# A change to a kernel

A Trainium2 kernel in raw Bass. Each change is traced through the code before it is run; then its result is given, and at the end why.

## The inputs

From the reference program:

~~~python
kernel_name = 'mk_xattn_ffn_d1_seqx_r2_4e2d91'
~~~

The reference program's inputs, by name, type and shape:

~~~text
x: float32 [8, 512, 2048]
ctx_4096: float32 [8, 512, 2048]
L0_xattn_Wt: float32 [512, 512]
L0_xattn_Wp: float32 [512, 512]
L0_xattn_Wg: float32 [512, 512]
L0_xattn_Wz: float32 [512, 64]
L0_xattn_gn_w: float32 [512]
L0_xattn_gn_b: float32 [512]
L0_ffn_up: float32 [16, 128, 512]
L0_ffn_down: float32 [16, 512, 128]
L0_ffn_perm: int32 [2048]
~~~

## The kernel

This version passes the check below. Parts that the changes do not touch are left out, as marked.

~~~python
from collections import Counter, defaultdict
from contextlib import ExitStack
import concourse.bass as bass
from concourse import mybir
F32 = mybir.dt.float32
F32R = mybir.dt.float32r
I32 = mybir.dt.int32
U32 = mybir.dt.uint32
ALU = mybir.AluOpType
ACT = mybir.ActivationFunctionType
AXIS = mybir.AxisListType
B = 8
C = 512
D = 2048
P = 128
NT = C // P
W = 512
NQ = D // W
ND = D // P
NM = 4
EPS = 1e-5
NRAW = 3
NFB = 6
TURN = [(15.9, 19.0, 22.3, 25.5)] + [(10.2, 15.0, 19.6, 24.2)] * 6
SBT = 5
UPS = (0, 2, 3)
S_EARLY = ([(-1 + 0.2 * dt, 0.5 + 0.2 * dt) for dt in range(4)],
           [(2.0, 2.5), (2.25, 2.75), (3.0, 3.25), (3.5, 3.75)])
S_LOAD = (-7.5, -6, -4.5, -2.8, -1, 3.2, 4.8, 6.8)
S_LATE = {4: 2.55, 5: 2.8, 6: 3.3, 7: 4.4}
def units(i):
    if i == 0:
        return []
    half = [8 * (i % 2) + h for h in range(8)]
    if i == 1:
        return [(h, [0]) for h in half]
    ws = [(h, [i - 2, i - 1]) for h in half]
    if i == B - 1:
# ... lines 39 to 41 left out
        ws += [(h, [i]) for h in range(ND) if h not in other[4:]]
    return ws
class Counts:
    def __init__(self):
        self.n = Counter()
        self.at = {}
    def up(self, signal, *key, sem=None, by=1):
        sem = sem or signal
        assert (signal, *key) not in self.at, (signal, key)
        self.n[sem] += by
        self.at[(signal, *key)] = (sem, self.n[sem])
        return (sem, self.n[sem])
    def dma(self, signal, *key, sem=None, count=1):
        return self.up(signal, *key, sem=sem, by=16 * count)
def plan():
    n = Counts()
    at, order, free, slot = n.at, [], {}, {}
# ... lines 59 to 61 left out
    def put(t, stage, *a):
        tasks.append((t, len(tasks), stage, a))
    def take(*buffers):
        return [t for k in buffers for t in held.pop(k, [])]
    def give(token, *buffers):
        for k in buffers:
            held[k].append(token)
    def ring(what, size):
        k = nxt[what] % size
        nxt[what] += 1
        return k
    def banks(k):
        return ("PP", k, 0), ("PP", k, 1)
    def parts(i):
        return (1, 2) if i == 0 or i % 2 else (2, 1)
    def s_half(i, dt):
        k = (dt + 2 * (i == 1)) % 4
        return ("R", 0 if k < 2 else parts(i)[0], k % 2)
    def y_unit(i, q):
        u, v = parts(i)
        return u if q % 2 else v
    def load_s(i, j):
        k = slot["s", i, j] = ring("raw", NRAW)
        free["s", i, j] = take(("raw", k))
        n.dma("s", i, j, sem=f"raw{k}", count=2)
        order.append(("load_s", i, j))
    def s_hi(i, dt):
        free["shi", i, dt] = take(s_half(i, dt))
        slot["half", i, dt] = s_half(i, dt)[1:]
        give(n.up("shi", i, dt), ("raw", slot["s", i, dt // 2]))
        order.append(("s_hi", i, dt))
    def s_lo(i, dt):
        give(n.up("slo", i, dt), ("raw", slot["s", i, dt // 2]))
        order.append(("s_lo", i, dt))
    def s_mm(i, dt, c1):
        if dt == 0:
            free["sb", i, c1] = take(("PP", c1 // 2, c1 % 2))
        t = n.up("smm", i, dt, c1)
        if c1 == NT - 1:
            give(t, s_half(i, dt))
        order.append(("s_mm", i, dt, c1))
    def load_x(i, ct):
        free["x", i, ct] = take(("X", ct))
        n.dma("x", i, ct, sem=f"xin{ct}")
        order.append(("load_x", i, ct))
    def bn_x(i, ct, q):
        n.up("bn1", i, ct, q)
        order.append(("bn_x", i, ct, q))
    def aggr_x(i):
        for ct in range(NT):
            n.up("mv1", i, ct)
        free["nmu", i] = take(("nmu",))
        n.up("nmu", i)
        order.append(("aggr_x", i))
    def root_x(i):
        free["rs1", i] = take(("rs1",))
        n.up("ve1", i)
        n.up("rs1", i)
        order.append(("root_x", i))
    def load_c(i, q):
        k = slot["c", i, q] = ring("raw", NRAW)
        free["c", i, q] = take(("raw", k))
        n.dma("c", i, q, sem=f"raw{k}")
        order.append(("load_c", i, q))
    def y_hi(i, q):
        u = slot["y", i, q] = y_unit(i, q)
        free["yhi", i, q] = take(("R", u, 0), ("R", u, 1))
        give(n.up("yhi", i, q), ("raw", slot["c", i, q]))
        order.append(("y_hi", i, q))
    def y_lo(i, q):
        give(n.up("ylo", i, q), ("raw", slot["c", i, q]))
        order.append(("y_lo", i, q))
    def add_c(i, q, ct):
        give(n.up("xc", i, q, ct), ("raw", slot["c", i, q]))
        order.append(("add_c", i, q, ct))
    def sum_c(i):
        free["scol", i] = take(("scol",))
        n.up("sst", i, 0)
        n.up("sst", i, 1)
        order.append(("sum_c", i))
    def store_sum(i):
        give(n.dma("vs", i), ("scol",))
        order.append(("store_sum", i))
    def spread_sum(i):
        free["sb", i] = take(("FB", SBT))
        n.dma("sb", i, sem="sbt")
        order.append(("spread_sum", i))
    def s_fix(i, c1):
        t = n.up("sfix", i, c1)
        if c1 == NT - 1:
            give(t, ("FB", SBT), ("nmu",))
        order.append(("s_fix", i, c1))
    def s_evh(i, c1):
        if c1 == 0:
            free["sev", i] = take(("R", 0, 0), ("R", 0, 1))
        t = n.up("sevh", i, c1)
        give(t, ("PP", c1 // 2, c1 % 2))
        order.append(("s_evh", i, c1))
    def s_evl(i, c1):
        t = n.up("sevl", i, c1)
        give(t, ("PP", c1 // 2, c1 % 2))
        if c1 == NT - 1:
            give(t, ("rs1",))
        order.append(("s_evl", i, c1))
    def y_mm(i, q, ot):
        free["y", i, q, ot] = take(("PP", 2 + ot // 2, ot % 2))
        t = n.up("ymm", i, q, ot)
        if ot == NT - 1:
            give(t, ("R", slot["y", i, q], 0), ("R", slot["y", i, q], 1))
        order.append(("y_mm", i, q, ot))
    def y_ev(i, q, pr):
        free["z", i, q, pr] = take(("Z", q, 2 * pr), ("Z", q, 2 * pr + 1))
        give(n.up("yev", i, q, pr), *banks(2 + pr))
        order.append(("y_ev", i, q, pr))
    def bn_y(i, q, ot):
        n.up("bny", i, q, ot)
        order.append(("bn_y", i, q, ot))
    def aggr_y(i):
        free["mvy", i] = take(("mvy",))
        for ot in range(NT + 1):
            n.up("mvy", i, ot)
        order.append(("aggr_y", i))
    def load_wph(i):
        free["wphl", i] = take(("HX",))
        n.dma("wphl", i)
        order.append(("load_wph", i))
    def load_wpl(i):
        u = parts(i)[1]
        free["wpll", i] = take(("R", u, 0), ("R", u, 1))
        n.dma("wpll", i)
        order.append(("load_wpl", i))
    def load_wg(i):
        k = slot["wg", i] = ring("raw", NRAW)
        free["wg", i] = take(("raw", k))
        n.dma("wg", i, sem=f"raw{k}")
        order.append(("load_wg", i))
    def v_mm(i, ot):
        free["v", i, ot] = take(("PP", ot // 2, ot % 2))
        t = n.up("vmm", i, ot)
        if ot == NT - 1:
            u = parts(i)[1]
            give(t, ("HX",), ("R", 0, 0), ("R", 0, 1))
            give(t, *([("R", u, 0), ("R", u, 1)] if i else [("G", 0), ("G", 1)]))
        order.append(("v_mm", i, ot))
    def v_att(i, ot):
        if ot == 0:
            free["att", i] = take(("att",))
        t = n.up("att", i, ot)
        give(t, ("PP", ot // 2, ot % 2))
        if ot == NT - 1:
            give(t, ("raw", slot["wg", i]))
        order.append(("v_att", i, ot))
    def g_bank(i):
        return (3, 1) if i == 0 else (1, 1)
    def g_mean_mm(i):
        free["gm", i] = take(("PP", *g_bank(i)))
        give(n.up("gmm", i, 0), ("att",))
        order.append(("g_mean_mm", i))
    def g_mean(i):
        for what in ("gm", "diff", "square", "sum", "att"):
            t = n.up("gst", i, what)
        order.append(("g_mean", i))
    def g_var_mm(i):
        n.up("gmm", i, 1)
        order.append(("g_var_mm", i))
    def g_var_a(i):
        give(n.up("gst", i, "va"), ("PP", *g_bank(i)))
        n.up("gst", i, "vaa")
        order.append(("g_var_a", i))
    def g_root(i):
        n.up("gpw", i, 0)
        n.up("gpw", i, 1)
        order.append(("g_root", i))
    def g_var_b(i):
        free["A", i] = take(("A",))
        free["bc", i] = take(("bc",))
        for what in ("r", "A", "mA", "bc"):
            n.up("gst", i, what)
        order.append(("g_var_b", i))
    def mean_x1(i):
        free["nm1", i] = take(("nm1",))
        t = [n.up("nm1", i, k) for k in range(2)]
        give(t[0], ("mvy",))
        give(t[1], ("scol",))
        order.append(("mean_x1", i))
    def x1_piece(i, ct, hf):
        t = n.up("x1", i, ct, hf)
        give(t, ("X", ct))
        if (ct, hf) == (NT - 1, 1):
            give(t, ("A",))
        order.append(("x1_piece", i, ct, hf))
    def square_x1(i, ct, hf):
        k = 2 * ct + hf
        if k == 0:
            free["sq", i] = take(("sq",))
        if i < B - 1:
            free["sqj", i, k] = take(*banks(2 + k % 2))
        t = n.up("sq", i, ct, hf)
        if i < B - 1:
            give(t, *banks(2 + k % 2))
        order.append(("square_x1", i, ct, hf))
    def sum_sq(i):
        free["vr", i] = take(("vr",))
        give(n.up("vr", i), ("sq",))
        order.append(("sum_sq", i))
    def root_x1(i):
        free["sd", i] = take(("sd",))
        for k in range(3):
            t = n.up("rs2", i, k)
            if k == 0:
                give(t, ("vr",))
        order.append(("root_x1", i))
    def shift_x1(i):
        free["nm2", i] = take(("nm2",))
        n.up("nm2", i)
        t = n.up("mb", i)
        give(t, ("bc",), ("nm1",))
        order.append(("shift_x1", i))
    def store_sd(i):
        give(n.dma("vq", i, count=8), ("sd",))
        order.append(("store_sd", i))
    def spread_sd(i):
        free["sm", i] = take(("SM", i % 2))
        n.dma("sdmb", i, sem=f"sdmb{i % 2}")
        order.append(("spread_sd", i))
    def xln2(i, ct):
        t = n.up("xln2", i, ct)
        if ct == NT - 1:
            give(t, ("nm2",))
        order.append(("xln2", i, ct))
    def turn(i, q, ct):
        if ct == 0:
            if i < B - 1:
                fb, sm = [("FB", k) for k in range(4)], [("SM", k) for k in range(2)]
                slot["tb", i, q] = sm if i == 0 and q % 2 else fb
            else:
                slot["tb", i, q] = [("raw", ring("raw", NRAW))]
            free["tb", i, q] = take(*slot["tb", i, q])
        t = n.up("tr", i, q, ct)
        give(t, ("Z", q, ct))
        order.append(("turn", i, q, ct))
    def store_x(i, q):
        give(n.dma("xg", i, q, sem=f"xg{q}", count=4), *slot["tb", i, q])
        order.append(("store_x", i, q))
    def raw_w(h):
        k = 2 * (h % 2) if h > 7 else 4
        return [("FB", k), ("FB", k + 1)]
    def load_raw(h):
        k = h % 2
        free["rw", h] = take(*raw_w(h))
        n.dma("rw", h, sem=f"rw{k}", count=2)
        order.append(("load_raw", h))
    def w_hi(h):
        k = h % 2
        free["wsp", h] = take(("WW", k, 0), ("WW", k, 1))
        give(n.up("whi", h), *raw_w(h))
        order.append(("w_hi", h))
    def w_lo(h):
        give(n.up("wlo", h), *raw_w(h))
        order.append(("w_lo", h))
    def keep_w(h):
        give(n.dma("wk", h, sem=f"wk{h % 2}"), ("WW", h % 2, 0), ("WW", h % 2, 1))
        order.append(("keep_w", h))
    def load_w(w, h, j):
        k = w % 2
        free["w", w, j] = take(("WW", k, j))
        n.dma("w", w, j, sem=f"w{k}{j}")
        order.append(("load_w", w, h, j))
    def gather(f, b, h):
        k = f % NFB
        free["g", f] = take(("FB", k))
        n.dma("g", f, sem=f"fb{k}")
        order.append(("gather", f, b, h))
    def g_hi(f, b):
        free["ghi", f] = take(("G", f % 2))
        n.up("ghi", f)
        order.append(("g_hi", f, b))
    def g_lo(f, b):
        n.up("glo", f)
        order.append(("g_lo", f, b))
    def resid(f, b):
        n.up("rmul", f)
        give(n.up("radd", f), ("SM", b % 2))
        order.append(("resid", f, b))
    def up_mm(f, p, k, w):
        slot["up", f, p] = k
        free["up", f, p] = take(*banks(k))
        t = n.up("up", f, p)
        give(t, ("WW", w % 2, 0))
        if p:
            give(t, ("G", f % 2))
        order.append(("up_mm", f, p, w))
    def gelu(f, p, kk, i):
        s = kk % 3
        buf = ("HX",) if s == 2 else ("R", parts(i)[0], s)
        slot["h", f, p] = buf
        free["h", f, p] = take(buf)
        n.up("hhi", f, p)
        n.up("gelu", f, p)
        order.append(("gelu", f, p))
    def h_lo(f, p):
        give(n.up("hlo", f, p), *banks(slot["up", f, p]))
        order.append(("h_lo", f, p))
    def dn_mm(f, p, w):
        if p == 0:
            free["dn", f] = take(("PP", 1, f % 2))
        t = n.up("dn", f, p)
        give(t, slot["h", f, p], ("WW", w % 2, 1))
        order.append(("dn_mm", f, p, w))
    def add_r(f):
        give(n.up("rr", f), ("PP", 1, f % 2))
        order.append(("add_r", f))
    def scatter(f, b, h):
        k = f % NFB
        give(n.dma("sc", f, sem=f"sc{k}"), ("FB", k))
        order.append(("scatter", f, b, h))
    def constants():
        n.up("half", 0)
        n.up("half", 1)
        for k in range(3):
            n.up("avg", k)
        n.up("bd0")
        order.append(("constants",))
    def load_setup():
        n.dma("wt")
        for g in range(2 * NT):
            n.dma("wz", g)
        for what in ("perm", "gw", "gb"):
            n.dma(what)
        order.append(("load_setup",))
    def load_wp():
        k = slot["wp"] = ring("raw", NRAW)
        free["wp"] = take(("raw", k))
        n.dma("wp", sem=f"raw{k}")
        order.append(("load_wp",))
    def wp_hi():
        give(n.up("wph"), ("raw", slot["wp"]))
        order.append(("wp_hi",))
    def wp_lo():
        give(n.up("wpl"), ("raw", slot["wp"]))
        order.append(("wp_lo",))
    def keep_wp():
        give(n.dma("wpk", count=2), ("HX",), ("G", 0), ("G", 1))
        order.append(("keep_wp",))
    def fold_mm():
        for pr in range(2):
            t = n.up("wc", pr)
        for q in range(NQ):
            for ct in range(NT):
                give(t, ("Z", q, ct))
        order.append(("fold_mm",))
    def fold_hi(pr):
        n.up("wch", pr)
        order.append(("fold_hi", pr))
    def fold_lo(pr):
        give(n.up("wcl", pr), *banks(2 + pr))
        order.append(("fold_lo", pr))
    put(-20, constants)
    put(-1.5, load_setup)
    put(5.2, load_wp)
    put(8.0, wp_hi)
    put(8.1, wp_lo)
    put(9.5, keep_wp)
    put(4.5, fold_mm)
    for pr in range(2):
        put(5.5 + 0.1 * pr, fold_hi, pr)
        put(5.7 + 0.1 * pr, fold_lo, pr)
    split = [(16 + 2 * k, h) for k, h in enumerate((10, 11, 12, 13, 14, 15, 8, 9))]
    split += [(88.3 + 2.9 * k, h) for k, h in enumerate((2, 3, 4, 5, 6, 7, 0, 1))]
    for t, h in split:
        put(t, load_raw, h)
        lag = 2.4 if h > 7 else 1.6
        put(t + lag, w_hi, h)
        put(t + lag + 0.2, w_lo, h)
        put(t + lag + 1.6, keep_w, h)
    base = [0, 36, 88] + [88 + 68 * k for k in range(1, B - 2)]
    f = 0
    w = 0
    w_used = {}
    kept = []
    for i in range(B):
        s0 = base[i]
        y0, v0, f0 = s0 + 16, s0 + 32, s0 + 36
        first = i == 0
        for j in range(8):
            put(s0 + (S_LOAD[j] if i > 1 else 0.3 if (i, j) == (1, 2) else 2 * j - (5 if i or j else 10)), load_s, i, j)
        for dt in range(ND):
            t = s0 + (dt - 2.6 if i < 2 else dt - 4.4 if dt < 4 else S_LATE.get(dt, dt - 2.6))
            put(t, s_hi, i, dt)
            put(t + 0.2, s_lo, i, dt)
            for c1 in range(NT):
                put(s0 + (dt + 0.25 * c1 if i < 2 or dt > 3 else S_EARLY[c1 // 2][dt][c1 % 2]), s_mm, i, dt, c1)
        for q in range(NQ):
            for ct in range(NT):
                t = s0 + 2.2 + 3.3 * ct + 0.8 * q if i == 2 else s0 + (4 * q + ct) * 0.85 + 0.9
                t = 11.9 + 1.2 * q + 0.29 * ct if first else s0 + 9.3 + 1.6 * ct + 0.4 * q if i == 1 else t
                put(t, bn_x, i, ct, q)
        if first:
            for ct in range(NT):
                put(3 + 2 * ct, load_x, i, ct)
        put(y0 + 2, aggr_x, i)
        put(y0 + 2.1, root_x, i)
        late = 1.0 if i == 1 else 0
        for q, t in enumerate((s0 + 9, s0 + 11, s0 + 13, y0 + 1.5 + late)):
            put(t, load_c, i, q)
        put(y0 + 2.5 + late, load_wg, i)
        for q, t in enumerate((y0 - 3, y0 + 0.4, y0 + 4.3, y0 + 8.3)):
            put(t, y_hi, i, q)
            put(t + 0.2, y_lo, i, q)
        for q, t in enumerate((y0 - 1, y0 + 1.2, y0 + 2.6, y0 + 4.6)):
            for ct in range(NT):
                put(t + 0.25 * ct + late, add_c, i, q, ct)
        put(y0 + 5.8 + late, sum_c, i)
        put(y0 + 5.9 + late, store_sum, i)
        put(y0 + 7.6 + late, spread_sum, i)
        for c1 in range(NT):
            put(y0 + 12.3 + 0.7 * c1, s_fix, i, c1)
            put(y0 + 12.5 + 0.7 * c1, s_evh, i, c1)
            put(y0 + 12.9 + 0.7 * c1, s_evl, i, c1)
        for q in range(NQ):
            for ot in range(NT):
                put(y0 + 4 * q + ot, y_mm, i, q, ot)
            for pr in range(2):
                t = y0 + 4 * q + 2 * pr + 2
                put(t, y_ev, i, q, pr)
                for e in range(2):
                    put(t + 0.6 + 0.5 * e, bn_y, i, q, 2 * pr + e)
        if i:
            put(y0 + 1, load_wph, i)
            put(y0 + 12.1, load_wpl, i)
        for ot in range(NT):
            put(v0 + ot + (0.5 if i and ot == NT - 1 else 0), v_mm, i, ot)
            put(v0 + ot + (1.4 if i and ot == NT - 1 else 0.95), v_att, i, ot)
        put(v0 + 3.4, aggr_y, i)
        put(f0 + 1.2, g_mean_mm, i)
        put(f0 + 1.25, g_mean, i)
        put(f0 + 2.3, g_var_mm, i)
        put(f0 + 2.35, g_var_a, i)
        put(f0 + 2.4, g_root, i)
        put(f0 + (3.9 if first else 4.97), g_var_b, i)
        last = i == B - 1
        for k in range(8):
            ct, hf = k // 2, k % 2
            t = f0 + 5 + 0.8 * k if first else f0 + 6.97 + (2 * (k // 2) + 0.02 * hf if i == 1 else 2 * k)
            put(t, x1_piece, i, ct, hf)
            put(t + 0.9 if first or last else base[i + 1] + 0.9 + 0.55 * k, square_x1, i, ct, hf)
            if hf and not last:
                put(base[2] + 3.3 * ct if i == 1 else t + 0.1, load_x, i + 1, ct)
        put(f0 + (4.1 if first else 5.1), mean_x1, i)
        e = f0 + 12 if first else f0 + 22.4 if last else base[i + 1] + 5.4
        put(e, sum_sq, i)
        put(e + 0.1, root_x1, i)
        put(e + 0.9, shift_x1, i)
        put(e + 1.2, store_sd, i)
        put(f0 + 33 if last else f0 + 29.5 if i == 0 else e + 5, spread_sd, i)
        for ct in range(NT):
            put(e + 1.1 + (0.6 if first else 0.9) * ct, xln2, i, ct)
        for q in range(NQ):
            t = base[i + 1] + TURN[i][q] if not last else e + 5.2 + 2 * q
            for ct in range(NT):
                put(t + 0.25 * ct, turn, i, q, ct)
            put(t + 1, store_x, i, q)
        ws = units(i)
        gs = [(b, h, x) for x, (h, bs) in enumerate(ws) for b in bs]
        end = len(gs)
        for g, (b, h, x) in enumerate(gs):
            lead = f0 + 2 * g
            put(max(lead - 4.85, v0 - 3 if g == 0 else v0 - 1), gather, f, b, h)
            put(lead - (2.3 if g else 3.0), g_hi, f, b)
            put(lead - (2.1 if g else 2.8), g_lo, f, b)
            put(lead - 0.8, resid, f, b)
            for p in range(2):
                kk = 2 * g + p
                left = 2 * end - kk
                tu = f0 + (kk - 1 if kk else -1)
                td = f0 + kk + 1.5
                if left < 3:
                    td = f0 + 2 * end + (-0.5 * left if last else (1.5, 0)[left - 1])
                put(tu, up_mm, f, p, UPS[(kk - 2 * end) % 3], w + x)
                put(tu + 0.6, gelu, f, p, kk, i)
                put(tu + 1.2, h_lo, f, p)
                put(td, dn_mm, f, p, w + x)
                w_used[w + x] = (tu + 0.55, td + 0.55)
            put(td + 0.45, add_r, f)
            put(td + 0.6, scatter, f, b, h)
            f += 1
        for x, (h, bs) in enumerate(ws):
            for j in range(2):
                if x < 2 and i < 3:
                    kept.append((w + x, j, h))
                    continue
                t = w_used[w + x - 2][j]
                t = max(t, y0 + 7 + 2 * x) if x < 2 else t
                put(t, load_w, w + x, h, j)
        w += len(ws)
    for t, _, stage, a in sorted(tasks, key=lambda t: t[:2]):
        stage(*a)
    for x, j, h in kept:
        at["w", x, j] = at["wlo", h]
    return order, at, free, slot, n.n
class Passed:
    def __init__(self, engine, sems):
        self.engine, self.sems, self.seen = engine, sems, {}
    def wait_ge(self, sem, value):
        if self.seen.get(sem, 0) < value:
            self.seen[sem] = value
            self.engine.wait_ge(self.sems[sem], value)
def build(nc, *args):
    with ExitStack() as ctx:
        build_in(nc, ctx, *args)
def build_in(nc, ctx, x, cx, xT, cT, Wt, WpT, Wg, WzT, gnw, gnb, up, down, perm, outs):
    def sb(name, shape, dt=F32):
        return ctx.enter_context(nc.sbuf_tensor(name, shape, dt))
    def f32(ap):
        return ap.bitcast(F32)
    order, at, free, slot, total = plan()
    S = {name: ctx.enter_context(nc.semaphore("s_" + name)) for name in total}
    PP = [ctx.enter_context(nc.psum_tensor(f"PP{k}", [P, 2, 512], F32)) for k in range(4)]
    X = sb("X", [P, NT, D])
    Z = sb("Z", [P, NT, D])
    R = [sb(f"R{k}", [P, 8, 512], F32R) for k in range(3)]
    HX = sb("HX", [P, 4, 512], F32R)
    RAW = [sb(f"RAW{k}", [P, 4, 512]) for k in range(NRAW)]
    WC = sb("WC", [P, 2, NT, C], F32R)
    WW = [sb(f"WW{k}", [P, 4, 512], F32R) for k in range(2)]
    GG = sb("GG", [P, 4, 512], F32R)
    G = [GG[:, 2 * k:2 * k + 2, :] for k in range(2)]
    FB = sb("FB", [P, NFB, 512])
    SMM = sb("SMM", [P, 4, 512])
    SM = [SMM[:, 2 * k:2 * k + 2, :] for k in range(2)]
    avg = sb("avg", [P, P])
    perm_sb = sb("perm_sb", [P, ND], I32)
    gw = sb("gw", [P, NT])
    gb = sb("gb", [P, NT])
    half = sb("half", [P, 2, NT])
    bn1 = sb("bn1", [P, NT, NQ * 6])
    bny = sb("bny", [P, NT, NQ * 6])
    mv1 = sb("mv1", [P, NT, 2])
    mvy = sb("mvy", [P, NT, 2])
    sq = sb("sq", [P, NT, 2])
    vr = sb("vr", [P, NT])
    nm1 = sb("nm1", [P, 2, NT])
    ve = sb("ve", [P, 3, NT])
    rs = sb("rs", [P, 3, NT])
    nmu = sb("nmu", [P, NT])
    nm2 = sb("nm2", [P, NT])
    sxc = sb("sxc", [P, NT, NQ])
    scol = sb("scol", [P, 2, NT])
    sd = sb("sd", [P, 2, NT])
    am = sb("am", [P, 2, NT])
    gm = sb("gm", [P, 2, NT])
    sm = sb("sm", [P, 6, NT])
    bc = sb("bc", [P, NT])
    xg_d = [nc.dram_tensor(f"xg_scratch{b}", [D, C], F32, kind="Internal") for b in range(B)]
    w_d = nc.dram_tensor("w_scratch", [ND, P, 4, 512], F32, kind="Internal")
    wp_d = nc.dram_tensor("wp_scratch", [P, 8, 512], F32, kind="Internal")
    vs_d = nc.dram_tensor("vs_scratch", [B, C], F32, kind="Internal")
    vq_d = nc.dram_tensor("vq_scratch", [B, 2, C], F32, kind="Internal")
    def cols(k):
        return slice(k * W, (k + 1) * W)
    def part(k):
        return slice(k * P, (k + 1) * P)
    def raw_tile(h):
        k = 2 * (h % 2) if h > 7 else 4
        return FB[:, k:k + 2, :]
    def s_bank(c1):
        return PP[c1 // 2][:, c1 % 2, :]
    def s_tile(i, dt, lo):
        u, h = slot["half", i, dt]
        return R[u][:, 4 * h + 2 * lo:4 * h + 2 * lo + 2, :]
    def s_raw(i, dt):
        return RAW[slot["s", i, dt // 2]][:].rearrange("p (w t) c -> p w t c", w=2)[:, :, dt % 2, :]
    def h_tile(f, p, lo):
        name, *k = slot["h", f, p]
        if name == "HX":
            return HX[:, 2 * lo:2 * lo + 2, :]
        return R[k[0]][:, 4 * k[1] + 2 * lo:4 * k[1] + 2 * lo + 2, :]
    def wpl_unit(i):
        return R[2 if i % 2 else 1] if i else GG
    def g_bank(i):
        return PP[3][:, 1, :] if i == 0 else PP[1][:, 1, :]
    def tb_tile(i, q):
        name, k = slot["tb", i, q][0]
        t = FB[:, 0:4, :] if name == "FB" else SMM[:] if name == "SM" else RAW[k][:]
        return t.rearrange("p a n -> p (a n)").rearrange("p (b c r) -> p b c r", b=16, c=4)
    def perm_of(h):
        return bass.IndirectOffsetOnAxis(ap=perm_sb[:, h:h + 1].bitcast(U32), axis=0)
    def tensor(eng):
        pe = Passed(eng, S)
        for stage, *a in order:
            if stage == "fold_mm":
                pe.wait_ge(*at["wt",])
                pe.wait_ge(*at["wz", 7])
                for ct in range(NT):
                    for ot in range(NT):
                        t = eng.matmul(PP[2 + ct // 2][:, ct % 2, part(ot)], Z[:, ot, part(ct)],
                                       Z[:, 0, 1024 + ot * P:1024 + (ot + 1) * P], start=True, stop=True)
                    if ct % 2:
                        t.then_inc(S["wc"], 1)
            elif stage == "s_mm":
                i, dt, c1 = a
                pe.wait_ge(*at["shi", i, dt])
                pe.wait_ge(*at["slo", i, dt])
                xh, ch = s_tile(i, dt, 0)[:, 0, :], s_tile(i, dt, 0)[:, 1, :]
                xl, cl = s_tile(i, dt, 1)[:, 0, :], s_tile(i, dt, 1)[:, 1, :]
                if dt == 0:
                    for t in free["sb", i, c1]:
                        pe.wait_ge(*t)
                for j, (l, r) in enumerate(((xl, ch), (xh, cl), (xh, ch))):
                    t = eng.matmul(s_bank(c1), l[:, part(c1)], r, start=(dt == 0 and j == 0),
                                   stop=(dt == ND - 1 and j == 2))
                t.then_inc(S["smm"], 1)
            elif stage == "y_mm":
# ... lines 675 to 682 left out
                for ct in range(NT):
                    for j, (l, r) in enumerate(((1, 0), (0, 4), (0, 0))):
                        t = eng.matmul(PP[2 + ot // 2][:, ot % 2, :], WC[:, l, ct, part(ot)], u[:, r + ct, :],
                                       start=(ct == 0 and j == 0), stop=(ct == NT - 1 and j == 2))
                t.then_inc(S["ymm"], 1)
            elif stage == "v_mm":
# ... lines 689 to 695 left out
                for c1 in range(NT):
                    for j, (l, r) in enumerate(((wpl_unit(i), 0), (HX, 4), (HX, 0))):
                        t = eng.matmul(s_bank(ot), l[:, c1, part(ot)], R[0][:, r + c1, :],
                                       start=(c1 == 0 and j == 0), stop=(c1 == NT - 1 and j == 2))
# ... lines 700 to 713 left out
            elif stage == "up_mm":
# ... lines 715 to 721 left out
                for e in range(2):
                    for j, (l, r) in enumerate(((1, 0), (0, 1), (0, 0))):
                        t = eng.matmul(PP[slot["up", f, p]][:, e, :], wt[:, l, part(2 * p + e)], g[:, r, :],
                                       start=(j == 0), stop=(j == 2))
                t.then_inc(S["up"], 1)
            elif stage == "dn_mm":
# ... lines 728 to 735 left out
                for e in range(2):
                    mt = 2 * p + e
                    for j, (l, r) in enumerate(((3, 0), (2, 1), (2, 0))):
                        t = eng.matmul(PP[1][:, f % 2, :], wt[:, l, part(mt)], h_tile(f, p, r)[:, e, :],
                                       start=(mt == 0 and j == 0), stop=(mt == NM - 1 and j == 2))
                t.then_inc(S["dn"], 1)
    def scalar(eng):
        act = Passed(eng, S)
        for stage, *a in order:
# ... lines 745 to 748 left out
            elif stage == "wp_hi":
                act.wait_ge(*at["wp",])
                eng.copy(HX[:], RAW[slot["wp"]][:]).then_inc(S["wph"], 1)
            elif stage == "w_hi":
                h = a[0]
                act.wait_ge(*at["rw", h])
                for t in free["wsp", h]:
                    act.wait_ge(*t)
                eng.copy(WW[h % 2][:, 0:4:2, :], raw_tile(h)).then_inc(S["whi"], 1)
            elif stage == "s_hi":
                i, dt = a
# ... lines 760 to 763 left out
            elif stage == "y_hi":
                i, q = a
                act.wait_ge(*at["c", i, q])
                for t in free["yhi", i, q]:
                    act.wait_ge(*t)
                eng.copy(R[slot["y", i, q]][:, 0:4, :], RAW[slot["c", i, q]][:]).then_inc(S["yhi"], 1)
            elif stage == "y_ev":
                i, q, pr = a
# ... lines 772 to 774 left out
                eng.copy(Z[:, 2 * pr:2 * pr + 2, cols(q)], PP[2 + pr][:]).then_inc(S["yev"], 1)
            elif stage == "s_evh":
                i, c1 = a
                act.wait_ge(*at["sfix", i, c1])
# ... lines 779 to 808 left out
            elif stage == "g_hi":
                f, b = a
                act.wait_ge(*at["g", f])
                for t in free["ghi", f]:
                    act.wait_ge(*t)
                eng.copy(G[f % 2][:, 0, :], FB[:, f % NFB, :]).then_inc(S["ghi"], 1)
            elif stage == "gelu":
                f, p = a
# ... lines 817 to 822 left out
    def vector(eng):
        dve = Passed(eng, S)
        for stage, *a in order:
# ... lines 826 to 858 left out
            elif stage == "y_lo":
                i, q = a
                dve.wait_ge(*at["yhi", i, q])
                u = R[slot["y", i, q]]
                eng.tensor_tensor(u[:, 4:8, :], RAW[slot["c", i, q]][:], f32(u[:, 0:4, :]),
                                  ALU.subtract).then_inc(S["ylo"], 1)
            elif stage == "add_c":
# ... lines 866 to 868 left out
                eng.tensor_tensor_reduce(out=X[:, ct, cols(q)], in0=X[:, ct, cols(q)],
                                         in1=RAW[slot["c", i, q]][:, ct, :], scale=1.0, scalar=0.0, op0=ALU.add,
                                         op1=ALU.add, accum_out=sxc[:, ct, q:q + 1]).then_inc(S["xc"], 1)
            elif stage == "sum_c":
# ... lines 873 to 879 left out
                eng.scalar_tensor_tensor(out=scol[:, 1, :], in0=mv1[:, :, 0], scalar=-float(D), in1=scol[:, 0, :],
                                         op0=ALU.mult, op1=ALU.add).then_inc(S["sst"], 1)
            elif stage == "s_fix":
                i, c1 = a
                dve.wait_ge(*at["smm", i, ND - 1, c1])
                dve.wait_ge(*at["sb", i])
                dve.wait_ge(*at["nmu", i])
                bank = s_bank(c1).rearrange("p (t n) -> p t n", t=NT)
                eng.scalar_tensor_tensor(out=bank, in0=FB[:, SBT, :].rearrange("p (n t) -> p t n", t=NT),
                                         scalar=nmu[:, c1:c1 + 1], in1=bank, op0=ALU.mult,
                                         op1=ALU.add).then_inc(S["sfix"], 1)
            elif stage == "s_evl":
                i, c1 = a
                dve.wait_ge(*at["sevh", i, c1])
# ... lines 894 to 911 left out
            elif stage == "v_att":
                i, ot = a
                dve.wait_ge(*at["vmm", i, ot])
                dve.wait_ge(*at["wg", i])
                if ot == 0:
                    for t in free["att", i]:
                        dve.wait_ge(*t)
                eng.tensor_tensor_reduce(out=s_bank(ot), in0=s_bank(ot), in1=RAW[slot["wg", i]][:, ot, :], scale=1.0,
                                         scalar=0.0, op0=ALU.mult, op1=ALU.add,
                                         accum_out=am[:, 0, ot:ot + 1]).then_inc(S["att"], 1)
# ... lines 922 to 1000 left out
            elif stage == "g_lo":
                f, b = a
                dve.wait_ge(*at["ghi", f])
                eng.tensor_tensor(G[f % 2][:, 1, :], FB[:, f % NFB, :], f32(G[f % 2][:, 0, :]),
                                  ALU.subtract).then_inc(S["glo"], 1)
            elif stage == "h_lo":
                f, p = a
                dve.wait_ge(*at["gelu", f, p])
                eng.tensor_tensor(h_tile(f, p, 1), PP[slot["up", f, p]][:], f32(h_tile(f, p, 0)),
                                  ALU.subtract).then_inc(S["hlo"], 1)
            elif stage == "add_r":
                f = a[0]
                dve.wait_ge(*at["dn", f, 1])
                dve.wait_ge(*at["radd", f])
                eng.tensor_tensor(FB[:, f % NFB, :], PP[1][:, f % 2, :], FB[:, f % NFB, :],
                                  ALU.add).then_inc(S["rr"], 1)
    def gpsimd(eng):
        pool = Passed(eng, S)
        for stage, *a in order:
            if stage == "wp_lo":
                pool.wait_ge(*at["wph",])
                eng.tensor_tensor(GG[:], RAW[slot["wp"]][:], f32(HX[:]), ALU.subtract).then_inc(S["wpl"], 1)
            elif stage == "w_lo":
                h = a[0]
                k = h % 2
                pool.wait_ge(*at["whi", h])
                eng.tensor_tensor(WW[k][:, 1:4:2, :], raw_tile(h), f32(WW[k][:, 0:4:2, :]),
                                  ALU.subtract).then_inc(S["wlo"], 1)
            elif stage == "root_x":
# ... lines 1030 to 1048 left out
            elif stage == "g_root":
# ... lines 1050 to 1053 left out
                eng.tensor_tensor(rs[:, 2, :], ve[:, 2, :], half[:, 0, :], ALU.pow).then_inc(S["gpw"], 1)
            elif stage == "gather":
                f, b, h = a
                for t in free["g", f]:
# ... lines 1058 to 1060 left out
                pool.wait_ge(*at["perm",])
                eng.indirect_dma_start(out=FB[:, f % NFB, :], out_offset=None, in_=xg_d[b][:, :],
                                       in_offset=perm_of(h)).then_inc(S[f"fb{f % NFB}"], 16)
            elif stage == "store_x":
                i, q = a
                pool.wait_ge(*at["tr", i, q, NT - 1])
                for r in range(4):
                    eng.dma_start(
                        xg_d[i][cols(q), part(r)].rearrange("(b j) c -> j b c", j=32),
                        tb_tile(i, q)[32 * r:32 * r + 32].rearrange("j b c r -> j b (c r)")).then_inc(S[f"xg{q}"], 16)
            elif stage == "resid":
                f, b = a
                pool.wait_ge(*at["ghi", f])
                pool.wait_ge(*at["glo", f])
                pool.wait_ge(*at["sdmb", b])
                eng.tensor_tensor(FB[:, f % NFB, :], FB[:, f % NFB, :], SM[b % 2][:, 0, :],
                                  ALU.mult).then_inc(S["rmul"], 1)
                pool.wait_ge(*at["rmul", f])
                eng.tensor_tensor(FB[:, f % NFB, :], FB[:, f % NFB, :], SM[b % 2][:, 1, :],
                                  ALU.add).then_inc(S["radd"], 1)
            elif stage == "scatter":
                f, b, h = a
                pool.wait_ge(*at["rr", f])
                eng.indirect_dma_start(out=outs[b][:, :], out_offset=perm_of(h), in_=FB[:, f % NFB, :],
                                       in_offset=None).then_inc(S[f"sc{f % NFB}"], 16)
    def sync(eng):
        sp = Passed(eng, S)
        for stage, *a in order:
            if stage == "load_setup":
                eng.dma_start(Z[:, :, 0:C], Wt.rearrange("(t p) c -> p t c", p=P)).then_inc(S["wt"], 16)
                sp.wait_ge(*at["bd0",])
                for g in range(2 * NT):
                    r = 64 * (g % 2)
                    eng.dma_start(Z[r:r + 64, 0, 1024 + 64 * g:1088 + 64 * g], WzT[g]).then_inc(S["wz"], 16)
                eng.dma_start(perm_sb[:], perm).then_inc(S["perm"], 16)
                eng.dma_start(gw[:], gnw).then_inc(S["gw"], 16)
                eng.dma_start(gb[:], gnb).then_inc(S["gb"], 16)
            elif stage == "load_wp":
                for t in free["wp"]:
                    sp.wait_ge(*t)
                eng.dma_start(RAW[slot["wp"]][:], WpT.rearrange("(t p) o -> p t o", p=P)).then_inc(
                    S[f"raw{slot['wp']}"], 16)
            elif stage == "keep_wp":
                sp.wait_ge(*at["wph",])
                sp.wait_ge(*at["wpl",])
                eng.dma_start(wp_d[:, 0:4, :], f32(HX[:])).then_inc(S["wpk"], 16)
                eng.dma_start(wp_d[:, 4:8, :], f32(GG[:])).then_inc(S["wpk"], 16)
            elif stage == "load_raw":
                h = a[0]
                k = h % 2
                for t in free["rw", h]:
                    sp.wait_ge(*t)
                eng.dma_start(raw_tile(h)[:, 0, :], up[h]).then_inc(S[f"rw{k}"], 16)
                eng.dma_start(raw_tile(h)[:, 1, :].rearrange("p (t d) -> p t d", t=NM),
                              down[h].rearrange("(t p) d -> p t d", p=P)).then_inc(S[f"rw{k}"], 16)
            elif stage == "keep_w":
                h = a[0]
                sp.wait_ge(*at["whi", h])
                sp.wait_ge(*at["wlo", h])
                eng.dma_start(w_d[h], f32(WW[h % 2][:])).then_inc(S[f"wk{h % 2}"], 16)
            elif stage == "load_s":
                i, j = a
                k = slot["s", i, j]
                for t in free["s", i, j]:
                    sp.wait_ge(*t)
                rows = slice(256 * j, 256 * (j + 1))
                eng.dma_start(RAW[k][:, 0:2, :], xT[i, rows, :].rearrange("(p t) c -> p t c", t=2)).then_inc(
                    S[f"raw{k}"], 16)
                eng.dma_start(RAW[k][:, 2:4, :], cT[i, rows, :].rearrange("(p t) c -> p t c", t=2)).then_inc(
                    S[f"raw{k}"], 16)
            elif stage == "load_x":
                i, ct = a
                for t in free["x", i, ct]:
                    sp.wait_ge(*t)
                eng.dma_start(X[:, ct, :], x[i, part(ct), :]).then_inc(S[f"xin{ct}"], 16)
            elif stage == "load_c":
                i, q = a
                k = slot["c", i, q]
                for t in free["c", i, q]:
                    sp.wait_ge(*t)
                eng.dma_start(RAW[k][:], cx[i, :, cols(q)].rearrange("(t p) d -> p t d", p=P)).then_inc(
                    S[f"raw{k}"], 16)
            elif stage == "load_wg":
                k = slot["wg", a[0]]
                for t in free["wg", a[0]]:
                    sp.wait_ge(*t)
                eng.dma_start(RAW[k][:], Wg.rearrange("(t p) o -> p t o", p=P)).then_inc(S[f"raw{k}"], 16)
            elif stage == "load_wph":
                for t in free["wphl", a[0]]:
                    sp.wait_ge(*t)
                sp.wait_ge(*at["wpk",])
                eng.dma_start(f32(HX[:]), wp_d[:, 0:4, :]).then_inc(S["wphl"], 16)
            elif stage == "load_wpl":
                for t in free["wpll", a[0]]:
                    sp.wait_ge(*t)
# ... lines 1156 to 1168 left out
            elif stage == "spread_sum":
                i = a[0]
                sp.wait_ge(*at["vs", i])
                for t in free["sb", i]:
                    sp.wait_ge(*t)
                eng.dma_start(FB[:, SBT, :], vs_d[i].partition_broadcast(P)).then_inc(S["sbt"], 16)
            elif stage == "store_sd":
                i = a[0]
# ... lines 1177 to 1201 left out
def kernel(x, ctx_4096, L0_xattn_Wt, L0_xattn_Wp, L0_xattn_Wg, L0_xattn_Wz, L0_xattn_gn_w, L0_xattn_gn_b,
# ... lines 1203 to 1206 left out
    ins = {
# ... lines 1208 to 1210 left out
        "gnw": np.asarray(L0_xattn_gn_w).reshape(4, 128).T, "gnb": np.asarray(L0_xattn_gn_b).reshape(4, 128).T,
        "up": L0_ffn_up, "down": L0_ffn_down, "perm": np.asarray(L0_ffn_perm).reshape(16, 128).T,
    }
    nc = bacc.Bacc("TRN2", target_bir_lowering=False, num_devices=1)
    arrays, args = {}, []
    for name, a in ins.items():
        a = np.ascontiguousarray(a)
        arrays["in_" + name] = a
        args.append(nc.dram_tensor("in_" + name, a.shape, mybir.dt.from_np(a.dtype), kind="ExternalInput").ap())
    args.append([nc.dram_tensor(f"out_{b}", (2048, 512), F32, kind="ExternalOutput").ap() for b in range(8)])
# ... lines 1221 to 1223 left out
    out = out.reshape(8, 2048, 4, 4, 32).transpose(0, 3, 2, 4, 1)
    return np.ascontiguousarray(out.reshape(8, 512, 2048))
~~~

## The check

Each version is built for the chip and then run in the instruction-level simulator with its race detector on. The run must end, and the outputs must be finite and agree with the reference within bounds. A version can fail by a data race, a semaphore race, a deadlock, NaN or inf, wrong values, a read of memory that it has not written, or a refusal by the build. The simulator fills memory that was never written with NaN and refuses most reads of bytes that still belong to an earlier tile. The race detector takes semaphore waits and drains, with what follows from them, as order. Queue order serves between TensorE's matmuls and transposes, except in the row-tile case below; on another engine it does not order a compute instruction's write after an earlier compute instruction's read, whatever the distance. It also counts as data races, when nothing orders them, two engines on one PSUM bank and 32-partition quadrant, reads included; two matmuls from different row tiles of one tiling mode into one bank and quadrant; and two Pool instructions in which different Q7 cores both read or both write the same 16 partitions, the cores being counted from each operand's start partition. A wait on an engine's compute instruction covers its earlier compute instructions. Most reads of SBUF or PSUM bytes last written under another tensor's name are refused, padding included.

## Change 1, to the kernel above

~~~diff
--- before.py
+++ after.py
@@ -191,7 +191,7 @@
         n.dma("wpll", i)
         order.append(("load_wpl", i))
     def load_wg(i):
-        k = slot["wg", i] = ring("raw", NRAW)
+        k = slot["wg", i] = slot["c", i, 3] if i == 2 else ring("raw", NRAW)
         free["wg", i] = take(("raw", k))
         n.dma("wg", i, sem=f"raw{k}")
         order.append(("load_wg", i))
@@ -304,12 +304,14 @@
         give(n.dma("xg", i, q, sem=f"xg{q}", count=4), *slot["tb", i, q])
         order.append(("store_x", i, q))
     def raw_w(h):
-        k = 2 * (h % 2) if h > 7 else 4
-        return [("FB", k), ("FB", k + 1)]
+        if h > 7:
+            return [("FB", 2 * (h % 2)), ("FB", 2 * (h % 2) + 1)]
+        return [("raw", slot["c", 2, 1 + h // 2 % 2])]
     def load_raw(h):
-        k = h % 2
+        sem = f"rw{h % 2}" if h > 7 else f"raw{raw_w(h)[0][1]}"
         free["rw", h] = take(*raw_w(h))
-        n.dma("rw", h, sem=f"rw{k}", count=2)
+        n.dma("rw", h, sem=sem, count=2)
+        slot["rw", h] = raw_w(h)[0], sem
         order.append(("load_raw", h))
     def w_hi(h):
         k = h % 2
@@ -426,14 +428,19 @@
     for pr in range(2):
         put(5.5 + 0.1 * pr, fold_hi, pr)
         put(5.7 + 0.1 * pr, fold_lo, pr)
-    split = [(16 + 2 * k, h) for k, h in enumerate((10, 11, 12, 13, 14, 15, 8, 9))]
-    split += [(88.3 + 2.9 * k, h) for k, h in enumerate((2, 3, 4, 5, 6, 7, 0, 1))]
-    for t, h in split:
+    for k, h in enumerate((10, 11, 12, 13, 14, 15, 8, 9)):
+        t = 13.5 + 2.3 * k
         put(t, load_raw, h)
-        lag = 2.4 if h > 7 else 1.6
-        put(t + lag, w_hi, h)
-        put(t + lag + 0.2, w_lo, h)
-        put(t + lag + 1.6, keep_w, h)
+        put(t + 3.3, w_hi, h)
+        put(t + 3.5, w_lo, h)
+        put(t + 4.9, keep_w, h)
+    for k, h in enumerate((2, 4, 6, 0)):
+        t = 104 + (2.5, 5.2, 8.9, 12.1)[k]
+        for e in range(2):
+            put(t, load_raw, h + e)
+            put(109.6 + 3.3 * k + 1.6 * e, w_hi, h + e)
+            put(109.8 + 3.3 * k + 1.6 * e, w_lo, h + e)
+            put(111.1 + 3.3 * k + 1.6 * e, keep_w, h + e)
     base = [0, 36, 88] + [88 + 68 * k for k in range(1, B - 2)]
     f = 0
     w = 0
@@ -464,7 +471,7 @@
         late = 1.0 if i == 1 else 0
         for q, t in enumerate((s0 + 9, s0 + 11, s0 + 13, y0 + 1.5 + late)):
             put(t, load_c, i, q)
-        put(y0 + 2.5 + late, load_wg, i)
+        put(y0 + (9 if i == 2 else 2.5 + late), load_wg, i)
         for q, t in enumerate((y0 - 3, y0 + 0.4, y0 + 4.3, y0 + 8.3)):
             put(t, y_hi, i, q)
             put(t + 0.2, y_lo, i, q)
@@ -475,9 +482,9 @@
         put(y0 + 5.9 + late, store_sum, i)
         put(y0 + 7.6 + late, spread_sum, i)
         for c1 in range(NT):
-            put(y0 + 12.3 + 0.7 * c1, s_fix, i, c1)
-            put(y0 + 12.5 + 0.7 * c1, s_evh, i, c1)
-            put(y0 + 12.9 + 0.7 * c1, s_evl, i, c1)
+            put(y0 + 11.9 + 0.7 * c1, s_fix, i, c1)
+            put(y0 + 12.1 + 0.7 * c1, s_evh, i, c1)
+            put(y0 + 12.5 + 0.7 * c1, s_evl, i, c1)
         for q in range(NQ):
             for ot in range(NT):
                 put(y0 + 4 * q + ot, y_mm, i, q, ot)
@@ -506,7 +513,7 @@
             put(t, x1_piece, i, ct, hf)
             put(t + 0.9 if first or last else base[i + 1] + 0.9 + 0.55 * k, square_x1, i, ct, hf)
             if hf and not last:
-                put(base[2] + 3.3 * ct if i == 1 else t + 0.1, load_x, i + 1, ct)
+                put(base[2] - 1.5 + 3.3 * ct if i == 1 else t + 0.1, load_x, i + 1, ct)
         put(f0 + (4.1 if first else 5.1), mean_x1, i)
         e = f0 + 12 if first else f0 + 22.4 if last else base[i + 1] + 5.4
         put(e, sum_sq, i)
@@ -526,10 +533,10 @@
         end = len(gs)
         for g, (b, h, x) in enumerate(gs):
             lead = f0 + 2 * g
-            put(max(lead - 4.85, v0 - 3 if g == 0 else v0 - 1), gather, f, b, h)
+            put(max(lead - 6, v0 - 3 if g == 0 else v0 - 1), gather, f, b, h)
             put(lead - (2.3 if g else 3.0), g_hi, f, b)
             put(lead - (2.1 if g else 2.8), g_lo, f, b)
-            put(lead - 0.8, resid, f, b)
+            put(lead - 1.5, resid, f, b)
             for p in range(2):
                 kk = 2 * g + p
                 left = 2 * end - kk
@@ -622,8 +629,8 @@
     def part(k):
         return slice(k * P, (k + 1) * P)
     def raw_tile(h):
-        k = 2 * (h % 2) if h > 7 else 4
-        return FB[:, k:k + 2, :]
+        name, k = slot["rw", h][0]
+        return FB[:, k:k + 2, :] if name == "FB" else RAW[k][:, 2 * (h % 2):2 * (h % 2) + 2, :]
     def s_bank(c1):
         return PP[c1 // 2][:, c1 % 2, :]
     def s_tile(i, dt, lo):
@@ -1110,9 +1117,9 @@
                 k = h % 2
                 for t in free["rw", h]:
                     sp.wait_ge(*t)
-                eng.dma_start(raw_tile(h)[:, 0, :], up[h]).then_inc(S[f"rw{k}"], 16)
+                eng.dma_start(raw_tile(h)[:, 0, :], up[h]).then_inc(S[slot["rw", h][1]], 16)
                 eng.dma_start(raw_tile(h)[:, 1, :].rearrange("p (t d) -> p t d", t=NM),
-                              down[h].rearrange("(t p) d -> p t d", p=P)).then_inc(S[f"rw{k}"], 16)
+                              down[h].rearrange("(t p) d -> p t d", p=P)).then_inc(S[slot["rw", h][1]], 16)
             elif stage == "keep_w":
                 h = a[0]
                 sp.wait_ge(*at["whi", h])
~~~

### Trace

1. The diff, hunk by hunk.
 - load_wg: for i == 2 the slot is that of c(2,3), and the ring is not advanced.
 - raw_w / load_raw: heads 8 to 15 stay in FB 0-3. Heads 0 to 7 move to RAW[slot c(2, 1 + h//2%2)], with increments on raw{k}. slot["rw", h] is added.
 - split: new times for heads 8-15, and pairs (2,3), (4,5), (6,7), (0,1) at 104 + 2.5, 5.2, 8.9, 12.1.
 - load_wg of i = 2 moves to y0 + 9.
 - s_fix, s_evh and s_evl come 0.4 earlier.
 - load_x of batch 2 comes 1.5 earlier.
 - gather has lead 6, and resid lead 1.5.
 - raw_tile returns a half of RAW[k] for low heads. The sync load uses slot["rw", h][1].

2. Ring and slots. For i = 2, s0 = 88 and y0 = 104. load_c is put at 97, 99, 101 and 105.5. With NRAW = 3 and q0 in buffer a, q1 is in a+1, q2 in a+2 and q3 in a again (mod 3). wg takes a at 113. Its take returns the tokens of the c(2,3) readers: y_hi and y_lo at 112.3 and 112.5, and add_c at 108.6 to 109.35. All precede 113 in the plan, so load_wg is covered. The next ring user is s(3,0) near 148.5, which takes tokens as usual.

3. Shapes of the new home. RAW[k] is [128, 4, 512]. Head h uses rows 2*(h%2) to 2*(h%2)+1, so 2 and 4 take rows 0:2, while 3 and 5 take rows 2:4. The copy into WW[h % 2][:, 0:4:2, :] is 2 by 512 on both sides. DMA, ScalarE and GpSimd may all use SBUF, so the operands are legal. No tensor is added, and SBUF does not grow.

4. Which buffer does each pair take? `1 + h // 2 % 2` evaluates left to right.
 - h = 2: 2//2 = 1, 1%2 = 1, so c(2,2), buffer a+2, loaded at 106.5.
 - h = 4: 2%2 = 0, so c(2,1), buffer a+1, at 109.2.
 - h = 6: 3%2 = 1, so c(2,2), at 112.9.
 - h = 0: c(2,1), at 116.1.

5. Are the readers of c(2,2) finished in the plan at 106.5? y_hi times are `(y0 - 3, y0 + 0.4, y0 + 4.3, y0 + 8.3)`, so q = 2 is at 108.3 and y_lo at 108.5. add_c for q = 2 is at y0 + 2.6 = 106.6 to 107.35. All these come after 106.5. The plan stages run in sorted time, and `take` pops only what earlier stages gave. load_c(2,2) at 101 emptied ("raw", a+2), and `give` for y_hi, y_lo and add_c of q = 2 has not run yet. So `free["rw", 2] = take(*raw_w(h))` is an empty list.

6. Does another SP wait cover it? The loop `for t in free["rw", h]: sp.wait_ge(*t)` makes no wait. Earlier on SP, load_c(2,3) waits for readers of buffer a, that is y_hi, y_lo and add_c of q = 0. y_hi(2,2) comes after these on ACT, so a wait on q = 0 does not cover it. add_c(2,2) likewise follows add_c(2,0). Other SP stages near this time, such as load_wph at 105, concern HX, and their tokens also come from earlier stages. A `free` wait on a later-planned signal cannot be produced by this plan. Nothing orders the DMA after those reads.

7. The collision in bytes. load_raw(2) writes RAW[a+2] rows 0 and 1, and load_raw(3) rows 2 and 3. y_hi(2,2) reads `RAW[slot["c", i, q]][:]`, all four rows; y_lo reads the same, and add_c reads row ct. The up and down weights can replace the context columns before they are copied. The write is also unordered with load_c(2,2)'s own DMA write, since SP never waits for that load. The Trainium skill's DMA page says that two DMAs on one queue are not ordered in their writes.

8. Semaphore values. With n for raw{a+2} before load_c(2,2), that load reaches n+16, head 2 reaches n+48 and head 3 reaches n+80. `act.wait_ge(*at["c", i, q])` asks for n+16, while increments of heads 2 and 3 may already be arriving. w_hi(2) asks for n+48 while head 3, issued right behind it, adds to the same semaphore. The DMA page warns that with two DMAs in flight on one semaphore a wait can pass early. A semaphore race is therefore a second candidate, and the w_hi part of it applies to every pair.

9. The other pairs. Pair (4,5) at 109.2 takes c(2,1), whose readers are y_hi at 104.4, y_lo at 104.6 and add_c at 105.2 to 105.95; all have given tokens. Head 5's take is empty, but it follows head 4's waits on SP. Pair (6,7) at 112.9 takes tokens of w_hi and w_lo of 2 and 3 (109.6 to 111.4). Pair (0,1) at 116.1 follows w_lo(5) at 114.7. These reuses are covered.

10. The remaining moves. The earlier load_x, s_fix, gather and resid keep their token waits or producer waits, since at and free are rebuilt by plan(). FB 4 and 5 no longer hold raw weights, which only frees those slots. Heads 8-15 keep rw0 and rw1, and each reuse of an FB pair waits for the w_hi and w_lo of two heads before. Parts of the scalar and sync functions are left out; they likely do not decide step 6.

11. Weighing. The unprotected write of heads 2 and 3 into RAW[a+2] is present on every schedule. It conflicts with load_c(2,2)'s write and then with add_c, y_hi and y_lo. The shared semaphore is the close competitor, but the overwriting DMA touches the bytes before its own increments arrive. Wrong values would follow only if the detector let both go. The forecast is a data race on the RAW buffer of c(2,2).

Verdict before the run: it fails with a data race (chance of passing: 4 in 100).

### Result

The version failed with a data race.

~~~text
RaceCondition: Single-core race (core 0)
WRITE(RAW1) without proper synchronization with prior op WRITE(RAW1) that updates s_raw1 to 336, but this WRITE only waited on s_raw1 >= 320. Both are SDMA packets (numbered per (queue, engine) ring, over the whole run, in the order their producers registered them): prior is packets on HWDGE queue of SP (qSPDynamicHW) engines 0,1,2,3,4,5,6,7,8,9,10,11,12,13,14,15 (#147 on engine 0); current is packets on HWDGE queue of SP (qSPDynamicHW) engines 0,1,2,3,4,5,6,7,8,9,10,11,12,13,14,15 (#150 on engine 0): same ring (engine 0), but no packet from #147 up to (not including) #150 carries DMB or WB, a [cut]
Prior Instruction I-421 :  SP DMACopy wait:S[s_slo]>=48 out=[dt.float32@RAW1_set:[[2048, 128], [512, 4], [1, 512]]] in=[dt.float32@in_cx_set+2098176:[[2048, 128], [262144, 4], [1, 512]]] queue=qSPDynamicHW mode=Copy oob_is_err=True cce_op=AluOpType.bypass single_packet=False ant_dge_precooked=True  update:S[s_raw1]+=16
Current Instruction I-431 :  SP DMACopy out=[dt.float32@RAW1_set:[[2048, 128], [1, 512]]] in=[dt.float32@in_up_set+131072:[[512, 128], [1, 512]]] queue=qSPDynamicHW mode=Copy oob_is_err=True cce_op=AluOpType.bypass single_packet=False ant_dge_precooked=True  update:S[s_raw1]+=16
~~~

## Trying a fix

Step 5: I-431 loads up[2] over I-421's c(2,2), 336 against 320 on s_raw1; the message is cut. `1 + h // 2 % 2` picks the later-read buffer first: swapping parity supplies the missing tokens at the planned times. Step 8's shared count needs separate semaphores too.

~~~diff
--- before.py
+++ after.py
@@ -307,7 +307,7 @@
         if h > 7:
             return [("FB", 2 * (h % 2)), ("FB", 2 * (h % 2) + 1)]
-        return [("raw", slot["c", 2, 1 + h // 2 % 2])]
+        return [("raw", slot["c", 2, 2 - h // 2 % 2])]
     def load_raw(h):
-        sem = f"rw{h % 2}" if h > 7 else f"raw{raw_w(h)[0][1]}"
+        sem = f"rw{h % 2 if h > 7 else h % 4}"
         free["rw", h] = take(*raw_w(h))
         n.dma("rw", h, sem=sem, count=2)
~~~

Heads 2 and 3 now take c(2,1) at 106.5, after its last reader at 105.95; heads 4 and 5 take c(2,2) at 109.2, after 108.5. Heads 6, 7, 0 and 1 wait for the splits two pairs back, which also orders each reuse of rw0 to rw3. Two semaphores are added. The main risk is a fault in the moved stages or in left-out branches that the first race hid. Chance of passing: 88 in 100.

The patched version passed the check.

The run confirms the swap and the separate counts together, though not on a chip; neither edit was tested alone. The patch cures the fault, keeps the planned times, and costs two semaphores. The forecast's "orders each reuse of rw0 to rw3" is too wide: heads 4 and 5 first reuse rw0 and rw1 after heads 8 and 9, ordered by SP's waits in `keep_w`. No other printed place needs mending.

## Why change 1 failed

The rule is that one queue does not order two DMA writes, from the Trainium skill's DMA page: only SP's waits, with what follows from them, keep a load off a buffer that another load is still writing or an engine still reads. Before the change low heads loaded into FB 4 and 5, apart from the RAW ring, and each after the first waited for the splits of the low head before. On a chip weights could replace context before it is read (not run).

The trace in hindsight. Steps 4 to 7 decided it: the slot arithmetic, the empty `take` and the unordered write over `load_c(2,2)`. Step 4's "evaluates left to right" holds only for `//` and `%`, since the `+` is applied last; its slots are right. The result fixes the buffer as RAW1 and n in step 8 as 320. The semaphore race of step 8 was not reported; the patched version does not have it, because the two heads of a pair, and the pairs next to each other, count on different semaphores of rw0 to rw3. Step 10's remark on the earlier gather leaned partly on left-out lines; the patched version keeps that timing and passes.

To carry over. When a load is moved into a buffer that another load still occupies, compare its planned time with every reader's `give`: a `take` misses every token given after it, here all of them, and the shared DMA queue does not order the two writes.
